# A change to a kernel

A Trainium2 kernel in raw Bass. Each change is traced through the code before it is run; then its result is given, and at the end why.

## The inputs

From the reference program:

~~~python
kernel_name = 'mk_xattn_ffn_d2_seqx_r8_34bc14'
~~~

The reference program's inputs, by name, type and shape:

~~~text
x: float32 [1, 1024, 128]
ctx_1024: float32 [1, 6404, 128]
mask_BxS2_ik0: int32 [1, 6404]
L0_xattn_Wq: float32 [128, 128]
L0_xattn_bq: float32 [128]
L0_xattn_Wk: float32 [128, 128]
L0_xattn_bk: float32 [128]
L0_xattn_Wv: float32 [128, 128]
L0_xattn_bv: float32 [128]
L0_ffn_norm_scale: float32 [128]
L0_ffn_wg: float32 [128, 16]
L0_ffn_bg: float32 [16]
L0_ffn_w1: float32 [16, 128, 256]
L0_ffn_b1: float32 [16, 256]
L0_ffn_w2: float32 [16, 128, 128]
L0_ffn_b2: float32 [16, 128]
L1_xattn_ln_l_w: float32 [128]
L1_xattn_ln_l_b: float32 [128]
L1_xattn_ln_c_w: float32 [128]
L1_xattn_ln_c_b: float32 [128]
L1_xattn_Wq: float32 [128, 1024]
L1_xattn_Wkv: float32 [128, 2048]
L1_xattn_Wo: float32 [1024, 128]
L1_xattn_bo: float32 [128]
L1_ffn_Wg: float32 [128, 8]
L1_ffn_We: float32 [8, 128, 128]
~~~

## The kernel

This version passes the check below. Parts that the changes do not touch are left out, as marked.

~~~python
import math
from contextlib import ExitStack
import concourse.bass as bass
from concourse import mybir
F32 = mybir.dt.float32
F16 = mybir.dt.float16
BF16 = mybir.dt.bfloat16
I32 = mybir.dt.int32
ALU = mybir.AluOpType
ACT = mybir.ActivationFunctionType
AX = mybir.AxisListType
P = 128
SQ = 1024
QT = SQ // P
SK = 6404
KT = -(-SK // P)
KC = -(-SK // 512)
KT4 = 4 * KC
KPAD = KT4 * P
LAST = SK - (KT - 1) * P
D = 128
H = 16
W0 = 8
QUADS = H // 4
D1 = 64
VW = 2 * D1 + 1
# ... lines 27 to 29 left out
E0 = 16
# ... lines 31 to 33 left out
EPS = 1e-5
LIMIT = 7.0
ALPHA = 1.702
MASKED = -10000.0
NO_KEY = -30000.0
CLIP = 11.0
SA = 16.0
SW = 256.0
SCORE = SA * SA
MASK_ROW = 24
MAX_ROW = 25
EXP_HI = math.exp(CLIP + SHIFT1)
EXP_LO = math.exp(-CLIP + SHIFT1)
WINDOW = 4
SPREAD = -MASKED - 200.0
ENTRY_SPREAD = 0.98 * SPREAD / 2 * SCORE / W0
C_ID = 0
C_ROWSEL = C_ID + P
C_NLOW_K = C_ROWSEL + 4
C_NLOW_Q = C_NLOW_K + 1
C_ADD_K = C_NLOW_Q + 1
C_ADD_Q = C_ADD_K + 1
C_MASKROW = C_ADD_Q + 1
C_TRI = C_MASKROW
C_LN = C_TRI + E0 * E0
C_VROW = C_LN + 4
C_N = C_VROW + 1
EW = 3 * P + 2
ARENA = 39984
W1_AT = 18240
PROJ = 3 * KC + 2
AHEAD = 3
def build(nc, x, ctx, ctx_t, mask, consts, mask_sel, w0, b0, bv0, norm_scale, wg0, bg0, ew0, b2,
          ln1, w1, wo, bo, wg1, we1, out):
    with ExitStack() as stack:
        def sb(name, shape, dt):
            return stack.enter_context(nc.sbuf_tensor(name, shape, dt))
        def psum(name, shape, dt):
            return stack.enter_context(nc.psum_tensor(name, shape, dt))
        def sem(name):
            return stack.enter_context(nc.semaphore(name))
# ... lines 75 to 82 left out
        class Region:
            def __init__(self, of, at=0):
                self.of, self.at = of, at
            def take(self, n, dt=F32):
                words = n if dt in (F32, I32) else -(-n // 2)
                v = self.of[:, self.at:self.at + words]
                self.at += words
                return v if dt == F32 else v.bitcast(dt)
# ... lines 91 to 125 left out
        h0 = xhat
        r = Region(arena)
        fT = r.take(SQ)
        ewb = r.take(2 * EW).rearrange("p (b n) -> p b n", b=2)
        fab = r.take(4 * SQ)
        fa, fb, fsig, fs = (fab[:, i * SQ:(i + 1) * SQ] for i in range(4))
        xn = r.take(QT * D).rearrange("p (t d) -> p t d", d=D)
        gT = r.take(SQ)[0:E0, :]
        b2s = r.take(D)[0:E0, :]
# ... lines 135 to 153 left out
        q1_hi = r.take(2 * SQ, F16).rearrange("p (b n) -> p b n", b=2)
# ... lines 155 to 157 left out
        proj_f = r.take(4 * 256).rearrange("p (b n) -> p b n", b=4)
# ... lines 159 to 163 left out
        k1 = r.take(2 * KPAD, F16).rearrange("p (b n) -> p b n", b=2)
# ... lines 165 to 167 left out
        v1 = [v1a, v1b]
# ... lines 169 to 208 left out
        def rowsel(j):
            return cst[:, C_ROWSEL + j:C_ROWSEL + j + 1]
        S = psum("S", [P, 2, SQ], F32)
        A = psum("A", [P, 4, 512], F32)
        S4 = S[:, :, :].rearrange("p b (c n) -> p (b c) n", n=512)
        T4 = A[:, :, :]
# ... lines 215 to 220 left out
        ld_w0 = sem("ld_w0")
        ld_b0 = sem("ld_b0")
        ld_ffn0 = sem("ld_ffn0")
        ld_ew = [sem("ld_ew0"), sem("ld_ew1")]
        ld_w1 = sem("ld_w1")
        ld_end = sem("ld_end")
        stored = sem("stored")
# ... lines 228 to 278 left out
        proj_read = sem("proj_read")
# ... lines 280 to 286 left out
        b2_ready = sem("b2_ready")
        ffn_base = sem("ffn_base")
        h_ready = sem("h_ready")
        a_ready = sem("a_ready")
        h_read = sem("h_read")
        sig_ready = sem("sig_ready")
        glu_done = sem("glu_done")
        s_ready = sem("s_ready")
        y_ready = sem("y_ready")
# ... lines 296 to 304 left out
        PIECE = KPAD // 4
        block = stack.enter_context(nc.Block())
        @block.sync
        def _(sp):
            sp.dma_start(cst[:, :], consts).then_inc(ld_cst, 16)
            sp.dma_start(xres[:, :, :], x.rearrange("(t p) d -> p t d", p=P)).then_inc(ld_x, 16)
            full = (KT - 1) * P
            sp.dma_start(c_raw[:, 0:KT - 1, :], ctx[0:full, :].rearrange("(t p) d -> p t d", p=P)).then_inc(ld_ctx, 16)
            sp.wait_ge(raw_zeroed, 1)
            sp.dma_start(c_raw[0:LAST, KT - 1, :], ctx[full:SK, :]).then_inc(ld_ctx, 16)
            sp.wait_ge(attn0_done, 1)
            for dst, src in ((b2s, b2), (nscale, norm_scale), (wg0s, wg0), (bg0s, bg0)):
                sp.dma_start(dst, src).then_inc(ld_ffn0, 16)
            sp.dma_start(w1f, w1).then_inc(ld_w1, 16)
            sp.dma_start(ln1s, ln1).then_inc(ld_w1, 16)
            for b in range(2):
                sp.dma_start(ewb[:, b, :], ew0[b, :, :]).then_inc(ld_ew[b], 16)
            with sp.Fori(0, E0 // 2 - 1) as i:
                for b in range(2):
                    sp.wait_ge(y_ready, 2 * i + b + 1)
                    sp.dma_start(ewb[:, b, :], ew0[2 * i + 2 + b, :, :]).then_inc(ld_ew[b], 16)
            sp.wait_ge(w1_split, 1)
            for dst, src in ((wos, wo), (we1s, we1), (bo1, bo), (wg1s, wg1)):
                sp.dma_start(dst, src).then_inc(ld_end, 16)
            sp.wait_ge(out_ready, 1)
            sp.dma_start(out.rearrange("(t p) d -> p t d", p=P), xres[:, :, :]).then_inc(stored, 16)
            sp.wait_ge(stored, 16)
        @block.gpsimd
        def _(pool):
            steps = [0]
            def step(ins):
                steps[0] += 1
                ins.then_inc(pool_step, 1)
                pool.wait_ge(pool_step, steps[0])
            nc.gpsimd.memset(c_raw[:, KT - 1:KT4, :], 0.0).then_inc(raw_zeroed, 1)
            pool.wait_ge(w0_split, 2)
            nc.gpsimd.memset(v0[:, :, :, 2 * W0:VW0], 1.0).then_inc(v0_ones, 1)
# ... lines 342 to 346 left out
            def low(n, o, f, h):
                pool.wait_ge(proj_done, n + 3)
                pool.wait_ge(proj_read, n + 2)
                nc.gpsimd.tensor_tensor(o, f, h, ALU.subtract).then_inc(proj_done, 1)
            def slots1(h, b, c, u, first=None, last=False):
                n = h * PROJ + 3 * c + (2 if first is None else first)
                flat = proj_f.rearrange("p b n -> p (b n)")
                if u < 2:
                    k = k1[D1:P, b, bass.ds(512 * c + 256 * u, 256)]
                    low(n + u, k, proj_f[D1:P, u, :], k)
                elif u == 2 and not last:
                    v = v1[b][:, bass.ds(4 * c, 4), :]
                    low(n + 2, v[:, :, 0:D1], proj_f[:, 2, :].rearrange("p (t w) -> p t w", w=D1), v[:, :, D1:2 * D1])
                elif u == 2:
                    v = v1[b][:, 4 * c:4 * c + 2, :]
                    pool.wait_ge(proj_done, n + 5)
                    pool.wait_ge(proj_read, n + 4)
                    nc.gpsimd.tensor_tensor(v[:, :, 0:D1], proj_f[:, 2, 0:2 * D1].rearrange("p (t w) -> p t w", w=D1),
                                            v[:, :, D1:2 * D1], ALU.subtract).then_inc(v1_last, 1)
                    pool.wait_ge(v1_last, h + 1)
                    v = v1[b][0:LAST, 4 * c + 2, :]
                    nc.gpsimd.tensor_tensor(v[:, 0:D1], proj_f[0:LAST, 2, 2 * D1:3 * D1], v[:, D1:2 * D1],
                                            ALU.subtract).then_inc(proj_done, 1)
                elif first is not None:
                    q = slice(first * 512, first * 512 + 512)
                    low(n + 3, q1_lo[:, b, q], flat[:, 0:512], q1_hi[:, b, q])
            def output1(h):
# ... lines 374 to 383 left out
                nc.gpsimd.tensor_tensor(o1[:, :, bass.ds(D1 * h, D1)], acc_s,
                                        rec.unsqueeze(2).to_broadcast([P, QT, D1]), ALU.mult).then_inc(head_done, 1)
            def projections1(h, b, out_head=None):
                for c in range(2):
                    for u in range(4):
# ... lines 389 to 407 left out
        def act_sqrt(act, n, std, var):
            act.wait_ge(var_ready, n)
            nc.scalar.activation(std, var, ACT.Sqrt).then_inc(std_ready, 1)
        @block.scalar
        def _(act):
            for dst, src, s in ((w0f, w0, ld_w0), (b0s, b0, ld_b0), (bvs, bv0, ld_b0),
                                (mask_i, mask, ld_mask), (msel_f, mask_sel, ld_mask), (cT, ctx_t, ld_ctx_t)):
                act.dma_start(dst, src).then_inc(s, 16)
            act_sqrt(act, 1, xstd, xvar)
            act.wait_ge(hatT_ready, 1)
            nc.scalar.activation(xT_hi, S[:, 0, :], ACT.Copy, scale=SA).then_inc(hatT_copied, 1)
            act.wait_ge(ld_ctx_t, 16)
            for i in range(4):
                nc.scalar.activation(cT_hi[:, i * PIECE:(i + 1) * PIECE], cT[:, i * PIECE:(i + 1) * PIECE],
                                     ACT.Copy, scale=SA).then_inc(cT_hi_ready, 1)
            act_sqrt(act, 2, cstd, cvar)
            act.sem_inc(yf_ready, 2)
            def scaled(c, b):
                act.wait_ge(tr_done, c + 3)
                act.wait_ge(cn_done, c + 1)
                nc.scalar.activation(yf[:, b, :], S4[:, b, :], ACT.Identity, bias=ln1c[:, 3:4],
                                     scale=ln1c[:, 2:3]).then_inc(yf_ready, 1)
            with act.Fori(0, KC // 2) as i:
                for b in range(2):
# ... lines 432 to 434 left out
            with act.Fori(0, KC) as c:
                for g in range(QUADS):
                    act.wait_ge(k0_psum, 4 * c + g + 1)
                    act.wait_ge(k0_done, 4 * c + g + 1)
                    nc.scalar.activation(kf[:, g, :], S4[:, g, :], ACT.Identity, bias=qkcol[:, QUADS + g:QUADS + g + 1],
                                         scale=1.0 / SW).then_inc(k0_f, 1)
                for u in range(4):
                    act.wait_ge(v0_psum, 4 * c + u + 1)
                    nc.scalar.activation(v0[:, 4 * c + u, :, W0:2 * W0],
                                         T4[:, u, 0:D].rearrange("p (h w) -> p h w", w=W0),
                                         ACT.Copy, scale=1.0 / SW).then_inc(v0_hi, 1)
            for g in range(QUADS):
                act.wait_ge(q0_psum, g + 1)
# ... lines 448 to 451 left out
                nc.scalar.activation(probs[:, g % 2, :], S[:, g % 2, :], ACT.Identity, bias=qkcol[:, g:g + 1],
                                     scale=SA / (SA * SW * math.sqrt(W0))).then_inc(q0_f, 1)
            nc.scalar.preload_act_table(ACT.Exp)
            act.sem_inc(exp_done[0], 2)
            def attention0(C0, NC):
                act.wait_ge(mx_read, 4 * NC * H + 4)
                act.wait_ge(maxT_read, 8)
                with act.Fori(0, NC * H) as n:
                    for u in range(4):
                        g = 4 * n + u
                        act.wait_ge(scores_ready[0], g + 1)
                        act.wait_ge(pv_done[0], g + 1)
                        nc.scalar.activation(probs0[u], S[:, u % 2, :], ACT.Exp, scale=1.0 / SCORE)\
                            .then_inc(exp_done[0], 1)
# ... lines 466 to 476 left out
            act.wait_ge(gateT_ready, 1)
            nc.scalar.copy(gT, S[0:E0, 0, :]).then_inc(gateT_copied, 1)
            nc.scalar.preload_act_table(ACT.Sigmoid)
            act.sem_inc(sig_ready, 1)
            with act.Fori(0, E0) as e:
                act.wait_ge(a_ready, e + 1)
                act.wait_ge(s_ready, e + 1)
                nc.scalar.activation(fsig, fa, ACT.Sigmoid, scale=ALPHA).then_inc(sig_ready, 1)
            act_sqrt(act, 5, xstd, xvar)
            act_sqrt(act, 6, xstd, xvar)
            act.wait_ge(hatT_ready, 3)
            nc.scalar.activation(probs[:, 0, :], S[:, 0, :], ACT.Identity, bias=ln1c[:, 1:2],
                                 scale=ln1c[:, 0:1]).then_inc(latf_ready, 1)
            nc.scalar.preload_act_table(ACT.Exp)
            def evacuate(n, out_hi, scale, width, at, rows=P):
                act.wait_ge(proj_psum, n + 1)
                src = T4[0:rows, 3, 0:width]
                f = proj_f[0:rows, :, :].rearrange("p b n -> p (b n)")[:, at:at + width]
                nc.scalar.activation(out_hi, src if len(out_hi.shape) == 2 else src.rearrange(
                    "p (t w) -> p t w", w=D1), ACT.Copy, scale=scale).then_inc(proj_hi, 1)
                nc.scalar.activation(f, src, ACT.Copy, scale=scale).then_inc(proj_read, 1)
            def k1_slot(n, c, half, b):
                act.wait_ge(proj_done, n + 3 - half)
                evacuate(n, k1[:, b, bass.ds(512 * c + 256 * half, 256)], 1.0 / SW, 256, 256 * half)
            def v1_slot(n, c, b, last):
                act.wait_ge(proj_done, n + 1)
                if not last:
                    evacuate(n, v1[b][:, bass.ds(4 * c, 4), D1:2 * D1], 1.0 / SW, 4 * D1, 512)
                    return
                act.wait_ge(proj_psum, n + 1)
                o = v1[b]
                nc.scalar.activation(o[:, 4 * c:4 * c + 2, D1:2 * D1], T4[:, 3, 0:2 * D1].rearrange(
                    "p (t w) -> p t w", w=D1), ACT.Copy, scale=1.0 / SW)
                nc.scalar.activation(o[0:LAST, 4 * c + 2, D1:2 * D1], T4[0:LAST, 3, 2 * D1:3 * D1], ACT.Copy,
                                     scale=1.0 / SW).then_inc(proj_hi, 1)
                nc.scalar.activation(proj_f[:, 2, 0:3 * D1], T4[:, 3, 0:3 * D1], ACT.Copy,
                                     scale=1.0 / SW).then_inc(proj_read, 1)
            def q1_slot(n, half, b):
                act.wait_ge(proj_done, n + 3)
                evacuate(n, q1_hi[:, b, half * 512:half * 512 + 512], 1.0 / SW, 512, 0)
            def slots1(h, b, c, u, first=None, last=False):
                n = h * PROJ + 3 * c + (2 if first is None else first)
                if u < 2:
                    k1_slot(n + u, c, u, b)
                elif u == 2:
                    v1_slot(n + 2, c, b, last)
                elif first is not None:
                    q1_slot(n + 3, first, b)
            def exp1(g, u):
                act.wait_ge(scores_ready[1], g + 1)
                act.wait_ge(pv_done[1], g + 1)
                nc.scalar.activation(probs1[u % 4], S[:, u % 2, :], ACT.Exp, bias=shift1,
                                     scale=1.0 / (SCORE * math.sqrt(D1))).then_inc(exp_done[1], 1)
            def copy_sums(h):
                act.wait_ge(pv_done[1], (h + 1) * KT4 + 4)
                act.wait_ge(head_done, h + 1)
                for k in range(3):
                    q = slice(3 * k, min(3 * k + 3, QT))
                    w = (q.stop - q.start) * VW
                    last = nc.scalar.copy(acc_f[:, q, :], T4[:, k, 0:w].rearrange("p (q w) -> p q w", w=VW))
                last.then_inc(acc_copied, 1)
            def head1(h, hb, first_head=False, last_head=False):
                def chunk(c, first=None, last=False):
                    for u in range(4):
                        if first == 0 and u == 0 and not first_head:
                            copy_sums(h - 1)
                        if not last_head:
                            slots1(h + 1, 1 - hb, c, u, first, last)
                        if not (last and last_head and u >= 4 - AHEAD):
                            exp1(h * KT4 + 4 * c + u + AHEAD, u + AHEAD)
                chunk(0, 0)
                chunk(1, 1)
                with act.Fori(2, KC - 1) as c:
                    chunk(c)
                chunk(KC - 1, last=True)
            act.sem_inc(exp_done[1], 2)
            act.wait_ge(v1_const, 1)
            for c in range(2):
                for u in range(4):
                    slots1(0, 0, c, u, c)
            with act.Fori(2, KC - 1) as c:
                for u in range(3):
                    slots1(0, 0, c, u)
            for u in range(3):
                slots1(0, 0, KC - 1, u, last=True)
            for u in range(AHEAD):
                exp1(u, u)
            head1(0, 0, first_head=True)
# ... lines 565 to 580 left out
        def _(pe):
            def transposes(n, src, dst):
                pe.wait_ge(hat_ready, n)
                for t in range(QT):
                    last = nc.tensor.transpose(dst[:, t * P:(t + 1) * P], src[:, t, :], ident)
                last.then_inc(hatT_ready, 1)
            def split_product(o, l_hi, l_lo, r_hi, r_lo, **kw):
                nc.tensor.matmul(o, l_hi, r_hi, start=True, stop=False, **kw)
                nc.tensor.matmul(o, l_lo, r_hi, start=False, stop=False, **kw)
                return nc.tensor.matmul(o, l_hi, r_lo, start=False, stop=True, **kw)
# ... lines 591 to 594 left out
            def ctx_transposes(c, b):
                pe.wait_ge(xb_ready, c + 1)
                pe.wait_ge(yf_ready, c + 1)
                for u in range(4):
                    last = nc.tensor.transpose(S4[:, b, u * P:(u + 1) * P], xb[:, b, u * P:(u + 1) * P], ident)
                last.then_inc(tr_done, 1)
# ... lines 601 to 636 left out
            def hi(p, q):
                return p[:, q * P:(q + 1) * P].bitcast(BF16)[:, 1::2]
# ... lines 639 to 658 left out
                def scores0(g, u, quad, h, t):
                    pe.wait_ge(exp_done[0], g + 1)
                    for half in range(2):
                        last = nc.tensor.matmul(S[:, u % 2, half * 512:half * 512 + 512], ks[:, quad, bass.ds(P * t, P)],
                                                qz[:, h, half * 512:half * 512 + 512], start=True, stop=True)
                    last.then_inc(scores_ready[0], 1)
                def pv0(g, u, h, t, a):
                    pe.wait_ge(low_ready[0], g + 1)
                    for q in range(QT):
                        o = T4[:, a, q * VW0:(q + 1) * VW0]
                        nc.tensor.matmul(o, hi(probs0[u], q), v0[:, t, h, 0:VW0], start=False, stop=False,
                                         skip_group_check=True)
                        last = nc.tensor.matmul(o[:, W0:VW0], plow0[u % 2][:, q * P:(q + 1) * P], v0[:, t, h, W0:VW0],
                                                start=False, stop=False, skip_group_check=True)
                    last.then_inc(pv_done[0], 1)
# ... lines 674 to 682 left out
                        def chunk(c, last):
                            for u in range(4):
                                g = 4 * (h * NC + c) + u
                                t = 4 * (C0 + c) + u
                                if not last or u < 4 - AHEAD:
                                    scores0(g + AHEAD, u + AHEAD, quad, h, t + AHEAD)
                                elif j < 3 or not last_quad:
                                    scores0(g + AHEAD, u + AHEAD, quad + (j == 3), h + 1, 4 * C0 + u + AHEAD - 4)
                                if not last and u == 0:
                                    pe.wait_ge(acc_zero, h + 1)
                                pv0(g, u, h, t, j % 2)
# ... lines 694 to 719 left out
            last.then_inc(b2_ready, 1)
            def expert_h(e, b, i):
                pe.wait_ge(ld_ew[b], 16 * i + 16)
                pe.wait_ge(h_read, e + 1)
                for ab in range(2):
                    for half in range(2):
                        n = slice(half * 512, half * 512 + 512)
                        last = nc.tensor.matmul(S[:, ab, n], ewb[:, b, ab * P:(ab + 1) * P], fT[:, n],
                                                start=True, stop=True)
                last.then_inc(h_ready, 1)
            def expert_y(e, b):
                pe.wait_ge(s_ready, e + 2)
                pe.wait_ge(y_added, e + 1)
                for t in range(QT):
                    last = nc.tensor.matmul(T4[:, t // 4, (t % 4) * P:(t % 4 + 1) * P], fs[:, t * P:(t + 1) * P],
                                            ewb[:, b, 2 * P:3 * P], start=True, stop=True)
                last.then_inc(y_ready, 1)
            expert_h(0, 0, 0)
            with pe.Fori(0, E0 // 2 - 1) as i:
                expert_h(2 * i + 1, 1, i)
                expert_y(2 * i, 0)
                expert_h(2 * i + 2, 0, i + 1)
                expert_y(2 * i + 1, 1)
            expert_h(E0 - 1, 1, E0 // 2 - 1)
            expert_y(E0 - 2, 0)
            expert_y(E0 - 1, 1)
            transposes(3, xn, S[:, 0, :])
            pe.wait_ge(w1_split, 1)
            pe.wait_ge(hatT_copied, 5)
            pe.wait_ge(v1_const, 1)
            bank = T4[:, 3, :]
            def k1_slot(h, n, c, half):
                pe.wait_ge(proj_read, n + 1)
                k = bass.ds(512 * c + 256 * half, 256)
                split_product(bank[:, 0:256], wk1_hi[:, h, :], wk1_lo[:, h, :], cn_hi[:, k], cn_lo[:, k])\
                    .then_inc(proj_psum, 1)
            def v1_slot(h, n, c, last):
                pe.wait_ge(proj_read, n + 1)
                for u in range(3 if last else 4):
                    t = bass.ds(512 * c + P * u, P)
                    o = bank[:, u * D1:(u + 1) * D1]
                    nc.tensor.matmul(o, cn_hi[:, t], wv1_hi[:, h, :], start=(u == 0), stop=False, skip_group_check=True)
                    nc.tensor.matmul(o, cn_hi[:, t], wv1_lo[:, h, :], start=False, stop=False, skip_group_check=True)
                    end = nc.tensor.matmul(o, cn_lo[:, t], wv1_hi[:, h, :], start=False, stop=True,
                                           skip_group_check=True)
                end.then_inc(proj_psum, 1)
            def q1_slot(h, n, half):
                pe.wait_ge(proj_read, n + 1)
                k = slice(half * 512, half * 512 + 512)
                split_product(bank, wq1_hi[:, h, :], wq1_lo[:, h, :], lat_hi[:, k], lat_lo[:, k])\
                    .then_inc(proj_psum, 1)
            def slots1(h, c, u, first=None, last=False):
                n = h * PROJ + 3 * c + (2 if first is None else first)
                if u < 2:
                    k1_slot(h, n + u, c, u)
                elif u == 2:
                    v1_slot(h, n + 2, c, last)
                elif first is not None:
                    q1_slot(h, n + 3, first)
            def scores1(g, u, hb, t):
                pe.wait_ge(exp_done[1], g + 1)
                for half in range(2):
                    n = slice(half * 512, half * 512 + 512)
                    k = k1[:, hb, bass.ds(P * t, P)]
                    nc.tensor.matmul(S[:, u % 2, n], k, q1_hi[:, hb, n], start=True, stop=False)
                    last = nc.tensor.matmul(S[:, u % 2, n], k, q1_lo[:, hb, n], start=False, stop=True)
                last.then_inc(scores_ready[1], 1)
            def pv1(g, u, hb, t, first):
                pe.wait_ge(low_ready[1], g + 1)
                for q in range(QT):
                    at = (q % 3) * VW
                    o = T4[:, q // 3, at:at + VW]
                    nc.tensor.matmul(o, hi(probs1[u], q), v1[hb][:, t, 0:VW], start=(first and q % 3 == 0),
                                     stop=False, skip_group_check=True)
                    last = nc.tensor.matmul(o[:, D1:VW], plow1[u % 2][:, q * P:(q + 1) * P], v1[hb][:, t, D1:VW],
                                            start=False, stop=False, skip_group_check=True)
                last.then_inc(pv_done[1], 1)
            def head1(h, hb, first_head=False, last_head=False):
                def chunk(c, first=None, last=False):
                    for u in range(4):
                        t = 4 * c + u
                        if not last_head:
                            slots1(h + 1, c, u, first, last)
                        if not last or u < 4 - AHEAD:
                            scores1(h * KT4 + t + AHEAD, u + AHEAD, hb, t + AHEAD)
                        elif not last_head:
                            pe.wait_ge(proj_done, (h + 1) * PROJ + 8 + 3)
                            scores1(h * KT4 + t + AHEAD, u + AHEAD, 1 - hb, u + AHEAD - 4)
                        if first == 0 and u == 0:
                            pe.wait_ge(proj_done, (h + 1) * PROJ + 3)
                            if not first_head:
                                pe.wait_ge(acc_copied, h)
                        pv1(h * KT4 + t, u, hb, t, first == 0 and u == 0)
                chunk(0, 0)
                chunk(1, 1)
                with pe.Fori(2, KC - 1) as c:
                    chunk(c)
                chunk(KC - 1, last=True)
            pe.sem_inc(pv_done[1], 4)
            for c in range(2):
                for u in range(4):
                    slots1(0, c, u, c)
            with pe.Fori(2, KC - 1) as c:
                for u in range(3):
                    slots1(0, c, u)
            for u in range(3):
                slots1(0, KC - 1, u, last=True)
            pe.wait_ge(proj_done, 8 + 3)
            for u in range(AHEAD):
                scores1(u, u, 0, u)
# ... lines 830 to 864 left out
        def _(dve):
            steps = [0]
            norms = [0]
            def step(ins):
                steps[0] += 1
                ins.then_inc(dve_step, 1)
                dve.wait_ge(dve_step, steps[0])
            def finish_stats(st, tmp, mean, var):
                step(nc.vector.tensor_tensor(mean, st[:, :, 1], st[:, :, 4], ALU.add))
                step(nc.vector.tensor_tensor(tmp, st[:, :, 1], st[:, :, 4], ALU.subtract))
                step(nc.vector.tensor_scalar(mean, mean, 0.5, None, ALU.mult))
                step(nc.vector.tensor_scalar(tmp, tmp, 0.5, None, ALU.mult))
                step(nc.vector.tensor_tensor(tmp, tmp, tmp, ALU.mult))
                step(nc.vector.tensor_tensor(var, st[:, :, 2], st[:, :, 5], ALU.add))
                step(nc.vector.tensor_scalar(var, var, 1.0 / D, EPS, ALU.mult, ALU.add))
                return nc.vector.tensor_tensor(var, var, tmp, ALU.add)
            def row_stats(src):
                for t in range(QT):
                    last = nc.vector.bn_stats(bst[:, t, :], src[:, t, :])
                step(last)
            def rsqrt_var(ins, std, out_rstd):
                norms[0] += 1
                ins.then_inc(var_ready, 1)
                dve.wait_ge(std_ready, norms[0])
                step(nc.vector.reciprocal(out_rstd, std))
            def layer_norm(src, dst, ready=None):
                row_stats(src)
                rsqrt_var(finish_stats(bst, stat[:, 0:QT], xmean, xvar), xstd, xrstd)
                for t in range(QT):
                    last = nc.vector.tensor_scalar(dst[:, t, :], src[:, t, :], xmean[:, t:t + 1], xrstd[:, t:t + 1],
                                                   ALU.subtract, ALU.mult)
                if ready:
                    last.then_inc(ready, 1)
                else:
                    step(last)
# ... lines 900 to 929 left out
            def normalized(c, b):
                dve.wait_ge(tr_done, c + 1)
                for u in range(4):
                    t = 4 * c + u
                    last = nc.vector.tensor_scalar(xb[:, b, u * P:(u + 1) * P], c_raw[:, t, :], cmean[:, bass.ds(t, 1)],
                                                   crstd[:, bass.ds(t, 1)], ALU.subtract, ALU.mult)
                last.then_inc(xb_ready, 1)
            def split(c, b):
                n = bass.ds(512 * c, 512)
                dve.wait_ge(yf_ready, c + 3)
                nc.vector.tensor_copy(cn_hi[:, n], yf[:, b, :]).then_inc(cn_hi_ready, 1)
                dve.wait_ge(cn_hi_ready, c + 1)
                nc.vector.tensor_tensor(cn_lo[:, n], yf[:, b, :], cn_hi[:, n], ALU.subtract).then_inc(cn_done, 1)
# ... lines 943 to 1031 left out
                def low0(g, u):
                    dve.wait_ge(exp_done[0], g + 3)
                    dve.wait_ge(pv_done[0], g + 3)
                    nc.vector.tensor_tensor(plow0[u % 2], probs0[u], probs0[u].bitcast(BF16)[:, 1::2], ALU.subtract)\
                        .then_inc(low_ready[0], 1)
                def lows0(h, c):
                    for u in range(4):
                        low0(4 * (h * NC + c) + u, u)
# ... lines 1040 to 1052 left out
                def head0(h, a, last_head=False):
                    with dve.Fori(1, NC) as c:
                        lows0(h, c)
                    if not last_head:
                        lows0(h + 1, 0)
                    output0(h, a)
# ... lines 1059 to 1087 left out
            step(nc.vector.tensor_tensor(xres[:, :, :], xres[:, :, :], xhat[:, :, :], ALU.add))
            def ranks(src, n, rk, buf, k):
                gt = buf[:, 0:QT * n * n].rearrange("p (t e f) -> p t e f", e=n, f=n)
                eq = buf[:, QT * n * n:2 * QT * n * n].rearrange("p (t e f) -> p t e f", e=n, f=n)
# ... lines 1092 to 1119 left out
            step(nc.vector.tensor_tensor(xres[:, :, :], xres[:, :, :], y8, ALU.add))
            dve.sem_inc(h_read, 1)
            dve.sem_inc(y_added, 1)
            dve.sem_inc(s_ready, 1)
            def expert_front(e, b):
                dve.wait_ge(h_ready, e + 1)
                dve.wait_ge(sig_ready, e + 1)
                dve.wait_ge(s_ready, e + 1)
                nc.vector.tensor_scalar(fa, S[:, 0, :], ewb[:, b, 3 * P:3 * P + 1], LIMIT, ALU.add, ALU.min)\
                    .then_inc(a_ready, 1)
                nc.vector.tensor_scalar(fb, S[:, 1, :], ewb[:, b, 3 * P + 1:3 * P + 2], LIMIT, ALU.add, ALU.min)\
                    .then_inc(h_read, 1)
            def expert_back(e):
                dve.wait_ge(h_read, e + 2)
                nc.vector.tensor_scalar(fb, fb, -LIMIT, 1.0, ALU.max, ALU.add).then_inc(glu_done, 1)
                dve.wait_ge(sig_ready, e + 2)
                nc.vector.tensor_tensor(fsig, fsig, fa, ALU.mult).then_inc(glu_done, 1)
                dve.wait_ge(glu_done, 2 * e + 2)
            def expert_s(e):
                nc.vector.tensor_tensor(fs, fsig, fb, ALU.mult).then_inc(s_ready, 1)
            def expert_add(e):
                dve.wait_ge(y_ready, e + 1)
                for t in range(QT):
                    last = nc.vector.scalar_tensor_tensor(out=xres[:, t, :], in0=y8[:, t, :],
                                                          scalar=gate[:, t, bass.ds(e, 1)], in1=xres[:, t, :],
                                                          op0=ALU.mult, op1=ALU.add)
                last.then_inc(y_added, 1)
            expert_front(0, 0)
            expert_back(0)
            expert_s(0)
            expert_front(1, 1)
            expert_add(0)
            expert_back(1)
            expert_s(1)
            with dve.Fori(1, E0 // 2) as i:
                for b in range(2):
                    e = 2 * i + b
                    expert_front(e, b)
                    expert_add(e - 1)
                    expert_back(e)
                    expert_s(e)
            expert_add(E0 - 1)
            dve.wait_ge(y_added, E0 + 1)
            layer_norm(xres, xhat)
            layer_norm(xhat, xn, hat_ready)
            dve.wait_ge(hat_ready, 3)
            dve.wait_ge(hatT_ready, 3)
            nc.vector.memset(v1[0], 0.0)
            step(nc.vector.memset(v1[1], 0.0))
            nc.vector.memset(shift1, SHIFT1)
            for b in range(2):
                nc.vector.memset(v1[b][:, 0:KT - 1, 2 * D1:VW], 1.0)
# ... lines 1172 to 1178 left out
            def clip(g, u):
                dve.wait_ge(exp_done[1], g + 3)
                nc.vector.tensor_scalar(probs1[u % 4], probs1[u % 4], EXP_HI, EXP_LO, ALU.min, ALU.max)\
                    .then_inc(clipped, 1)
            def low1(g, u):
                dve.wait_ge(clipped, g + 1)
                dve.wait_ge(pv_done[1], g + 3)
                nc.vector.tensor_tensor(plow1[u % 2], probs1[u], probs1[u].bitcast(BF16)[:, 1::2], ALU.subtract)\
                    .then_inc(low_ready[1], 1)
            def head1(h, first_head=False, last_head=False):
                def chunk(c, last=False):
                    for u in range(4):
                        g = h * KT4 + 4 * c + u
                        if not (last and last_head and u == 3):
                            clip(g + 1, u + 1)
                        low1(g, u)
                chunk(0)
                if not first_head:
                    reciprocals(h - 1)
                with dve.Fori(1, KC - 1) as c:
                    chunk(c)
                chunk(KC - 1, True)
            def reciprocals(h):
                dve.wait_ge(acc_copied, h + 1)
                nc.vector.tensor_scalar(rec, acc_f[:, :, 2 * D1], SA, None, ALU.mult).then_inc(acc_rec, 1)
                dve.wait_ge(acc_rec, 2 * h + 1)
                nc.vector.reciprocal(rec, rec).then_inc(acc_rec, 1)
# ... lines 1206 to 1244 left out
def kernel(**inputs):
# ... lines 1246 to 1250 left out
    def rows0(w):
        t = np.zeros((D, H, 4, W0), f32)
        t[:, :, 0:3, :] = w.T.reshape(D, H, 1, W0)
        return t.reshape(D, H * 32)
    def col0(b):
        t = np.zeros((H, 4, W0), f32)
        t[:, 0:3, :] = b.reshape(H, 1, W0)
        return t.reshape(QUADS, P).T
    def twice(w):
        t = np.zeros((D, H, 2, D1), f32)
        t[...] = w.reshape(D, H, 1, D1)
        return t.reshape(D, H * 2 * D1)
    def bcast(v):
        return np.broadcast_to(v, (P, v.shape[-1]))
# ... lines 1265 to 1313 left out
    args = {k: nc.dram_tensor(f"in_{k}", v.shape, mybir.dt.from_np(v.dtype), kind="ExternalInput").ap()
            for k, v in arrays.items()}
    out = nc.dram_tensor("out_x", (SQ, D), F32, kind="ExternalOutput").ap()
# ... lines 1317 to 1320 left out
~~~

## The check

Each version is built for the chip and then run in the instruction-level simulator with its race detector on. The run must end, and the outputs must be finite and agree with the reference within bounds. A version can fail by a data race, a semaphore race, a deadlock, NaN or inf, wrong values, a read of memory that it has not written, or a refusal by the build. The simulator fills memory that was never written with NaN and refuses most reads of bytes that still belong to an earlier tile.

## Change 1, to the kernel above

~~~diff
--- before.py
+++ after.py
@@ -59,6 +59,7 @@
 C_VROW = C_LN + 4
 C_N = C_VROW + 1
 EW = 3 * P + 2
+EWBUF = 4
 ARENA = 39984
 W1_AT = 18240
 PROJ = 3 * KC + 2
@@ -126,9 +127,10 @@
         h0 = xhat
         r = Region(arena)
         fT = r.take(SQ)
-        ewb = r.take(2 * EW).rearrange("p (b n) -> p b n", b=2)
-        fab = r.take(4 * SQ)
-        fa, fb, fsig, fs = (fab[:, i * SQ:(i + 1) * SQ] for i in range(4))
+        ewb = r.take(EWBUF * EW).rearrange("p (b n) -> p b n", b=EWBUF)
+        fab = r.take(7 * SQ)
+        fa, fb, fsig = ([fab[:, (2 * i + j) * SQ:(2 * i + j + 1) * SQ] for j in range(2)] for i in range(3))
+        fs = fab[:, 6 * SQ:7 * SQ]
         xn = r.take(QT * D).rearrange("p (t d) -> p t d", d=D)
         gT = r.take(SQ)[0:E0, :]
         b2s = r.take(D)[0:E0, :]
@@ -221,7 +223,7 @@
         ld_w0 = sem("ld_w0")
         ld_b0 = sem("ld_b0")
         ld_ffn0 = sem("ld_ffn0")
-        ld_ew = [sem("ld_ew0"), sem("ld_ew1")]
+        ld_ew = [sem(f"ld_ew{b}") for b in range(EWBUF)]
         ld_w1 = sem("ld_w1")
         ld_end = sem("ld_end")
         stored = sem("stored")
@@ -287,7 +289,9 @@
         b2_ready = sem("b2_ready")
         ffn_base = sem("ffn_base")
         h_ready = sem("h_ready")
+        a_raw = sem("a_raw")
         a_ready = sem("a_ready")
+        b_ready = sem("b_ready")
         h_read = sem("h_read")
         sig_ready = sem("sig_ready")
         glu_done = sem("glu_done")
@@ -315,14 +319,14 @@
             sp.wait_ge(attn0_done, 1)
             for dst, src in ((b2s, b2), (nscale, norm_scale), (wg0s, wg0), (bg0s, bg0)):
                 sp.dma_start(dst, src).then_inc(ld_ffn0, 16)
+            for b in range(EWBUF):
+                sp.dma_start(ewb[:, b, :], ew0[b, :, :]).then_inc(ld_ew[b], 16)
             sp.dma_start(w1f, w1).then_inc(ld_w1, 16)
             sp.dma_start(ln1s, ln1).then_inc(ld_w1, 16)
-            for b in range(2):
-                sp.dma_start(ewb[:, b, :], ew0[b, :, :]).then_inc(ld_ew[b], 16)
-            with sp.Fori(0, E0 // 2 - 1) as i:
-                for b in range(2):
-                    sp.wait_ge(y_ready, 2 * i + b + 1)
-                    sp.dma_start(ewb[:, b, :], ew0[2 * i + 2 + b, :, :]).then_inc(ld_ew[b], 16)
+            with sp.Fori(0, E0 // EWBUF - 1) as i:
+                for b in range(EWBUF):
+                    sp.wait_ge(y_ready, EWBUF * i + b + 1)
+                    sp.dma_start(ewb[:, b, :], ew0[EWBUF * i + EWBUF + b, :, :]).then_inc(ld_ew[b], 16)
             sp.wait_ge(w1_split, 1)
             for dst, src in ((wos, wo), (we1s, we1), (bo1, bo), (wg1s, wg1)):
                 sp.dma_start(dst, src).then_inc(ld_end, 16)
@@ -477,51 +481,60 @@
             act.wait_ge(gateT_ready, 1)
             nc.scalar.copy(gT, S[0:E0, 0, :]).then_inc(gateT_copied, 1)
             nc.scalar.preload_act_table(ACT.Sigmoid)
-            act.sem_inc(sig_ready, 1)
-            with act.Fori(0, E0) as e:
-                act.wait_ge(a_ready, e + 1)
-                act.wait_ge(s_ready, e + 1)
-                nc.scalar.activation(fsig, fa, ACT.Sigmoid, scale=ALPHA).then_inc(sig_ready, 1)
+            with act.Fori(0, E0 // EWBUF) as i:
+                for b in range(EWBUF):
+                    e = EWBUF * i + b
+                    act.wait_ge(h_ready, e + 1)
+                    act.wait_ge(glu_done, e + 1)
+                    nc.scalar.activation(fa[b % 2], S[:, 0, :], ACT.Identity, bias=ewb[:, b, 3 * P:3 * P + 1])\
+                        .then_inc(a_raw, 1)
+                    act.wait_ge(s_ready, e + 1)
+                    nc.scalar.activation(fb[b % 2], S[:, 1, :], ACT.Identity, bias=ewb[:, b, 3 * P + 1:3 * P + 2])\
+                        .then_inc(h_read, 1)
+                    act.wait_ge(a_ready, e + 1)
+                    nc.scalar.activation(fsig[b % 2], fa[b % 2], ACT.Sigmoid, scale=ALPHA).then_inc(sig_ready, 1)
             act_sqrt(act, 5, xstd, xvar)
             act_sqrt(act, 6, xstd, xvar)
             act.wait_ge(hatT_ready, 3)
             nc.scalar.activation(probs[:, 0, :], S[:, 0, :], ACT.Identity, bias=ln1c[:, 1:2],
                                  scale=ln1c[:, 0:1]).then_inc(latf_ready, 1)
             nc.scalar.preload_act_table(ACT.Exp)
-            def evacuate(n, out_hi, scale, width, at, rows=P):
+            def evacuate(n, out_hi, scale, width, at, bank, rows=P):
                 act.wait_ge(proj_psum, n + 1)
-                src = T4[0:rows, 3, 0:width]
+                src = T4[0:rows, bank, 0:width]
                 f = proj_f[0:rows, :, :].rearrange("p b n -> p (b n)")[:, at:at + width]
                 nc.scalar.activation(out_hi, src if len(out_hi.shape) == 2 else src.rearrange(
                     "p (t w) -> p t w", w=D1), ACT.Copy, scale=scale).then_inc(proj_hi, 1)
                 nc.scalar.activation(f, src, ACT.Copy, scale=scale).then_inc(proj_read, 1)
-            def k1_slot(n, c, half, b):
+            def k1_slot(n, c, half, b, bank):
                 act.wait_ge(proj_done, n + 3 - half)
-                evacuate(n, k1[:, b, bass.ds(512 * c + 256 * half, 256)], 1.0 / SW, 256, 256 * half)
-            def v1_slot(n, c, b, last):
+                evacuate(n, k1[:, b, bass.ds(512 * c + 256 * half, 256)], 1.0 / SW, 256, 256 * half,
+                         bank)
+            def v1_slot(n, c, b, last, bank):
                 act.wait_ge(proj_done, n + 1)
                 if not last:
-                    evacuate(n, v1[b][:, bass.ds(4 * c, 4), D1:2 * D1], 1.0 / SW, 4 * D1, 512)
+                    evacuate(n, v1[b][:, bass.ds(4 * c, 4), D1:2 * D1], 1.0 / SW, 4 * D1, 512, bank)
                     return
                 act.wait_ge(proj_psum, n + 1)
                 o = v1[b]
-                nc.scalar.activation(o[:, 4 * c:4 * c + 2, D1:2 * D1], T4[:, 3, 0:2 * D1].rearrange(
+                nc.scalar.activation(o[:, 4 * c:4 * c + 2, D1:2 * D1], T4[:, bank, 0:2 * D1].rearrange(
                     "p (t w) -> p t w", w=D1), ACT.Copy, scale=1.0 / SW)
-                nc.scalar.activation(o[0:LAST, 4 * c + 2, D1:2 * D1], T4[0:LAST, 3, 2 * D1:3 * D1], ACT.Copy,
+                nc.scalar.activation(o[0:LAST, 4 * c + 2, D1:2 * D1], T4[0:LAST, bank, 2 * D1:3 * D1], ACT.Copy,
                                      scale=1.0 / SW).then_inc(proj_hi, 1)
-                nc.scalar.activation(proj_f[:, 2, 0:3 * D1], T4[:, 3, 0:3 * D1], ACT.Copy,
+                nc.scalar.activation(proj_f[:, 2, 0:3 * D1], T4[:, bank, 0:3 * D1], ACT.Copy,
                                      scale=1.0 / SW).then_inc(proj_read, 1)
-            def q1_slot(n, half, b):
+            def q1_slot(n, half, b, bank):
                 act.wait_ge(proj_done, n + 3)
-                evacuate(n, q1_hi[:, b, half * 512:half * 512 + 512], 1.0 / SW, 512, 0)
-            def slots1(h, b, c, u, first=None, last=False):
+                evacuate(n, q1_hi[:, b, half * 512:half * 512 + 512], 1.0 / SW, 512, 0, bank)
+            def slots1(h, b, c, u, first=None, last=False, early=False):
                 n = h * PROJ + 3 * c + (2 if first is None else first)
+                bank = 3 - u if early else 3
                 if u < 2:
-                    k1_slot(n + u, c, u, b)
+                    k1_slot(n + u, c, u, b, bank)
                 elif u == 2:
-                    v1_slot(n + 2, c, b, last)
+                    v1_slot(n + 2, c, b, last, bank)
                 elif first is not None:
-                    q1_slot(n + 3, first, b)
+                    q1_slot(n + 3, first, b, bank)
             def exp1(g, u):
                 act.wait_ge(scores_ready[1], g + 1)
                 act.wait_ge(pv_done[1], g + 1)
@@ -553,12 +566,12 @@
             act.wait_ge(v1_const, 1)
             for c in range(2):
                 for u in range(4):
-                    slots1(0, 0, c, u, c)
+                    slots1(0, 0, c, u, c, early=True)
             with act.Fori(2, KC - 1) as c:
                 for u in range(3):
-                    slots1(0, 0, c, u)
+                    slots1(0, 0, c, u, early=True)
             for u in range(3):
-                slots1(0, 0, KC - 1, u, last=True)
+                slots1(0, 0, KC - 1, u, last=True, early=True)
             for u in range(AHEAD):
                 exp1(u, u)
             head1(0, 0, first_head=True)
@@ -728,33 +741,40 @@
                                                 start=True, stop=True)
                 last.then_inc(h_ready, 1)
             def expert_y(e, b):
-                pe.wait_ge(s_ready, e + 2)
+                pe.wait_ge(s_ready, e + 3)
                 pe.wait_ge(y_added, e + 1)
                 for t in range(QT):
                     last = nc.tensor.matmul(T4[:, t // 4, (t % 4) * P:(t % 4 + 1) * P], fs[:, t * P:(t + 1) * P],
                                             ewb[:, b, 2 * P:3 * P], start=True, stop=True)
                 last.then_inc(y_ready, 1)
             expert_h(0, 0, 0)
-            with pe.Fori(0, E0 // 2 - 1) as i:
-                expert_h(2 * i + 1, 1, i)
-                expert_y(2 * i, 0)
-                expert_h(2 * i + 2, 0, i + 1)
-                expert_y(2 * i + 1, 1)
-            expert_h(E0 - 1, 1, E0 // 2 - 1)
-            expert_y(E0 - 2, 0)
-            expert_y(E0 - 1, 1)
+            with pe.Fori(0, E0 // EWBUF - 1) as i:
+                for b in range(EWBUF):
+                    e = EWBUF * i + b
+                    expert_h(e + 1, (b + 1) % EWBUF, i + (b + 1) // EWBUF)
+                    expert_y(e, b)
+            for b in range(EWBUF):
+                e = E0 - EWBUF + b
+                if b < EWBUF - 1:
+                    expert_h(e + 1, b + 1, E0 // EWBUF - 1)
+                expert_y(e, b)
             transposes(3, xn, S[:, 0, :])
             pe.wait_ge(w1_split, 1)
             pe.wait_ge(hatT_copied, 5)
             pe.wait_ge(v1_const, 1)
-            bank = T4[:, 3, :]
-            def k1_slot(h, n, c, half):
-                pe.wait_ge(proj_read, n + 1)
+            def free_bank(n, u, early):
+                if not early:
+                    pe.wait_ge(proj_read, n + 1)
+                elif not isinstance(n, int) or n >= 3:
+                    pe.wait_ge(proj_read, n - 1)
+                return T4[:, 3 - u if early else 3, :]
+            def k1_slot(h, n, c, half, early):
+                bank = free_bank(n, half, early)
                 k = bass.ds(512 * c + 256 * half, 256)
                 split_product(bank[:, 0:256], wk1_hi[:, h, :], wk1_lo[:, h, :], cn_hi[:, k], cn_lo[:, k])\
                     .then_inc(proj_psum, 1)
-            def v1_slot(h, n, c, last):
-                pe.wait_ge(proj_read, n + 1)
+            def v1_slot(h, n, c, last, early):
+                bank = free_bank(n, 2, early)
                 for u in range(3 if last else 4):
                     t = bass.ds(512 * c + P * u, P)
                     o = bank[:, u * D1:(u + 1) * D1]
@@ -763,19 +783,19 @@
                     end = nc.tensor.matmul(o, cn_lo[:, t], wv1_hi[:, h, :], start=False, stop=True,
                                            skip_group_check=True)
                 end.then_inc(proj_psum, 1)
-            def q1_slot(h, n, half):
-                pe.wait_ge(proj_read, n + 1)
+            def q1_slot(h, n, half, early):
+                bank = free_bank(n, 3, early)
                 k = slice(half * 512, half * 512 + 512)
                 split_product(bank, wq1_hi[:, h, :], wq1_lo[:, h, :], lat_hi[:, k], lat_lo[:, k])\
                     .then_inc(proj_psum, 1)
-            def slots1(h, c, u, first=None, last=False):
+            def slots1(h, c, u, first=None, last=False, early=False):
                 n = h * PROJ + 3 * c + (2 if first is None else first)
                 if u < 2:
-                    k1_slot(h, n + u, c, u)
+                    k1_slot(h, n + u, c, u, early)
                 elif u == 2:
-                    v1_slot(h, n + 2, c, last)
+                    v1_slot(h, n + 2, c, last, early)
                 elif first is not None:
-                    q1_slot(h, n + 3, first)
+                    q1_slot(h, n + 3, first, early)
             def scores1(g, u, hb, t):
                 pe.wait_ge(exp_done[1], g + 1)
                 for half in range(2):
@@ -818,12 +838,12 @@
             pe.sem_inc(pv_done[1], 4)
             for c in range(2):
                 for u in range(4):
-                    slots1(0, c, u, c)
+                    slots1(0, c, u, c, early=True)
             with pe.Fori(2, KC - 1) as c:
                 for u in range(3):
-                    slots1(0, c, u)
+                    slots1(0, c, u, early=True)
             for u in range(3):
-                slots1(0, KC - 1, u, last=True)
+                slots1(0, KC - 1, u, last=True, early=True)
             pe.wait_ge(proj_done, 8 + 3)
             for u in range(AHEAD):
                 scores1(u, u, 0, u)
@@ -1120,23 +1140,20 @@
             step(nc.vector.tensor_tensor(xres[:, :, :], xres[:, :, :], y8, ALU.add))
             dve.sem_inc(h_read, 1)
             dve.sem_inc(y_added, 1)
-            dve.sem_inc(s_ready, 1)
-            def expert_front(e, b):
-                dve.wait_ge(h_ready, e + 1)
+            dve.sem_inc(s_ready, 2)
+            dve.sem_inc(glu_done, 2)
+            def expert_clips(e, b):
+                dve.wait_ge(a_raw, e + 1)
+                nc.vector.tensor_scalar(fa[b], fa[b], LIMIT, None, ALU.min).then_inc(a_ready, 1)
+                dve.wait_ge(h_read, e + 2)
+                nc.vector.tensor_scalar(fb[b], fb[b], LIMIT, -LIMIT, ALU.min, ALU.max).then_inc(b_ready, 1)
+            def expert_s(e, b):
                 dve.wait_ge(sig_ready, e + 1)
-                dve.wait_ge(s_ready, e + 1)
-                nc.vector.tensor_scalar(fa, S[:, 0, :], ewb[:, b, 3 * P:3 * P + 1], LIMIT, ALU.add, ALU.min)\
-                    .then_inc(a_ready, 1)
-                nc.vector.tensor_scalar(fb, S[:, 1, :], ewb[:, b, 3 * P + 1:3 * P + 2], LIMIT, ALU.add, ALU.min)\
-                    .then_inc(h_read, 1)
-            def expert_back(e):
-                dve.wait_ge(h_read, e + 2)
-                nc.vector.tensor_scalar(fb, fb, -LIMIT, 1.0, ALU.max, ALU.add).then_inc(glu_done, 1)
-                dve.wait_ge(sig_ready, e + 2)
-                nc.vector.tensor_tensor(fsig, fsig, fa, ALU.mult).then_inc(glu_done, 1)
-                dve.wait_ge(glu_done, 2 * e + 2)
-            def expert_s(e):
-                nc.vector.tensor_tensor(fs, fsig, fb, ALU.mult).then_inc(s_ready, 1)
+                nc.vector.tensor_tensor(fsig[b], fsig[b], fa[b], ALU.mult).then_inc(glu_done, 1)
+                dve.wait_ge(glu_done, e + 3)
+                dve.wait_ge(b_ready, e + 1)
+                nc.vector.scalar_tensor_tensor(out=fs, in0=fb[b], scalar=1.0, in1=fsig[b], op0=ALU.add, op1=ALU.mult)\
+                    .then_inc(s_ready, 1)
             def expert_add(e):
                 dve.wait_ge(y_ready, e + 1)
                 for t in range(QT):
@@ -1144,28 +1161,25 @@
                                                           scalar=gate[:, t, bass.ds(e, 1)], in1=xres[:, t, :],
                                                           op0=ALU.mult, op1=ALU.add)
                 last.then_inc(y_added, 1)
-            expert_front(0, 0)
-            expert_back(0)
-            expert_s(0)
-            expert_front(1, 1)
+            expert_clips(0, 0)
+            expert_s(0, 0)
+            expert_clips(1, 1)
             expert_add(0)
-            expert_back(1)
-            expert_s(1)
+            expert_s(1, 1)
             with dve.Fori(1, E0 // 2) as i:
                 for b in range(2):
                     e = 2 * i + b
-                    expert_front(e, b)
+                    expert_clips(e, b)
                     expert_add(e - 1)
-                    expert_back(e)
-                    expert_s(e)
+                    expert_s(e, b)
             expert_add(E0 - 1)
             dve.wait_ge(y_added, E0 + 1)
             layer_norm(xres, xhat)
             layer_norm(xhat, xn, hat_ready)
             dve.wait_ge(hat_ready, 3)
             dve.wait_ge(hatT_ready, 3)
-            nc.vector.memset(v1[0], 0.0)
-            step(nc.vector.memset(v1[1], 0.0))
+            nc.vector.memset(v1[0][:, KT - 1:KT4, :], 0.0)
+            step(nc.vector.memset(v1[1][:, KT - 1:KT4, :], 0.0))
             nc.vector.memset(shift1, SHIFT1)
             for b in range(2):
                 nc.vector.memset(v1[b][:, 0:KT - 1, 2 * D1:VW], 1.0)
~~~

### Trace

1. The diff, in order.
- `EWBUF = 4`. `ewb` grows from 2 to 4 slots of 386 words, and `fab` from 4 to 7 SQ. `fa`, `fb` and `fsig` become pairs; `fs` is `fab[6*SQ:7*SQ]`. Everything later in that region moves.
- Semaphores: four `ld_ew`, plus `a_raw` and `b_ready`.
- SP: the `ew0` loads are four deep and precede `w1f`.
- ACT: it evacuates S with biases into `fa`/`fb` and increments `a_raw` and `h_read`. The initial `sig_ready` increment is gone.
- ACT and PE: head-0 projections use T4 bank `3 - u` when `early`.
- PE: the expert loop is unrolled by four, and `s_ready` is waited at e+3.
- DVE: it clips in place, forms `fs` in one fused instruction, and starts `s_ready` and `glu_done` at 2.
- DVE: the v1 zeroing shrinks to tiles `KT-1:KT4`.

2. Arena. The printed takes before the omitted lines were 1024+772+4096+1024+1024+128 = 8068 words. They are now 1024+1544+7168+1024+1024+128 = 11912. `ARENA` is 39984 and `W1_AT` is 18240, so 6328 words remain below `W1_AT` if the region begins at 0. Lines 135 to 153 are left out, so the exact total cannot be formed. The enlarged loads follow `sp.wait_ge(attn0_done, 1)`. The printed takes do not reach `W1_AT`; what follows them stays open.

3. Does every expert get its weights? Initially slots 0..3 hold experts 0..3. SP runs i = 0, 1, 2 and loads 4i+4+b. At i=0, b=0 it waits `y_ready` 1 and loads expert 4; at i=2, b=3 it waits 12 and loads 15. Each `ld_ew` ends at 64.
 PE at i=0 runs h(1, slot 1, 16), y0, h2, y1, h3, y2, then h(4, slot 0, i+1), which waits 32. At i=2, b=3 it runs h(12, slot 0, 3), which waits 64. The tail runs h13, h14 and h15 with 64, and y12..y15. Each is done once.
 Could a load replace a bias while ACT reads it? y(e) waits `s_ready` e+3, which follows DVE's `a_ready` and `b_ready` work on both biased results. `y_ready` therefore covers the bias reads as well. ACT's bias read follows `h_ready`, which PE raises after its own `ld_ew` wait.

4. S reuse. PE waits `h_read` e+1 before h(e). DVE supplies 1, and ACT adds one per expert after its read of S[:,1]. For h1 the count 2 means fb(0) is complete. Does that also cover the earlier read of S[:,0]? It is an older ACT instruction, and the Trainium skill states that ScalarE is strict FIFO; the increment sits on the later activation. The order of the two reads holds, and PE cannot pass on the first alone.
 Two engines now increment `h_read`. Can ACT meet PE's first wait? ACT's first increment needs `h_ready` 1, which itself follows that wait, so only DVE's increment can meet it. The final S reads precede DVE's `h_read` 17, then `hat_ready`, then the last transposes.

5. Pair reuse by counts. After expert j, `glu_done` and `s_ready` are both j+3.
 - ACT at e=0 and e=1 needs 1 and 2; both start at 2.
 - At e=2, writing `fa[0]` needs `glu_done` 3, so the product of expert 0 has read it. That product followed `sig_ready` 1, so the sigmoid read is past too.
 - Writing `fb[0]` needs `s_ready` 3, so the fused read is past. The same wait protects `fsig[0]`.
 - At e=15 both waits are 16, which is expert 13 complete.
 ACT `b%2` over four and DVE `b` over two both equal e mod 2.

6. DVE's own dependencies. The clip of `fa` waits `a_raw` e+1 and the clip of `fb` waits `h_read` e+2. For e=0 the latter is 2, met by ACT's own increment. The product waits `sig_ready` e+1, and ACT raised that only after `a_ready`, so the clipped value has landed. The fused instruction waits `glu_done` e+3 and `b_ready` e+1. These matter because the Trainium skill, on the Vector engine's DRAIN, says it does not make a same-engine read after write safe. Both waits name the right producer.
 Is `fs` overwritten while y(e-1) reads it? `expert_add(e - 1)` stands before `expert_s(e)` and waits `y_ready` e. The last add waits 16.

7. Arithmetic. Before: min(a+bias,7), sigmoid(1.702a)·a, times (clamp(b)+1). Now the bias comes through Identity, then min; b is clipped to [-7,7]; the fused form is (fb+1)·fsig. It is the same function. The PSUM inputs go to ScalarE and the other operands are SBUF fp32, all from partition 0.

8. Is there a cycle? h0; ACT fa0 and fb0; DVE clips 0; sigmoid 0; s0; y0 needs `s_ready` 3. PE h1 needs `h_read` 2, already given. DVE clips(1) needs a_raw 2 and `h_read` 3, which ACT gives after sigmoid 0. Then add(0), s1, and y1 with `y_added` 2. For h4, PE needs the expert 4 load, which needs y0; y0 precedes h4. In the middle, h12 needs the load after y8, already issued. SP later waits `w1_split`, whose inputs were queued before the refill loop. No cycle appears.

9. Early projection banks. Slots 0..7 use banks 3,2,1,0,3,2,1,0. From c=2, slots 8,9,10 use 3,2,1, and 11 uses 3 again. The old wait of n+1 for slot n makes `proj_read` j+2 after slot j is read.
 - Slot 3: wait 2, bank 0, not used by slots 0..2.
 - Slot 4: wait 3 = slot 1 read; its bank was slot 0's.
 - Slot 8: wait 7 = slot 5 read; its bank was slot 4's.
 - Slot 11: wait 10 = slot 8 read, exactly the reuse.
 - Chunk 12: slots 38,39,40 wait 37,38,39 = slots 35,36,37 read, again exact.
 ACT takes the same `3 - u`; with `u` in half, 2 or 3 the banks agree. The last-chunk v1 reads bank 1 in all three activations, and the full read carries `proj_read`, behind the others in FIFO.
 Slots 0..2 have no bank wait. Of their banks 3, 2 and 1, only bank 1 last held `expert_y` output, read by `expert_add(15)` before `hat_ready` 3; PE is also past `v1_const` and `hatT_copied` 5. Whatever gave the initial `proj_read` count is left out, but no bank data here depends on it.

10. Leaving the early phase. Head 0's first side slot is n=41, not early, and waits `proj_read` 42 = slot 40 read. It precedes `pv1(0)`, which starts banks 0..2. All ScalarE reads of those banks are therefore past. Accumulation restarts with `start` at q = 0, 3, 6, one per bank. The Trainium skill says that clears the bits of the whole bank in the written quadrants, so leftovers of the projections do not add. SBUF slots `proj_f` keep their old `proj_done` waits.

11. v1 zeroing. KT=51, KT4=52, LAST=4. Chunks 0..11 write high and low halves of tiles 0..47; the last writes 48 and 49 fully, and rows 0..3 of 50. The ones column is set for 0..49. Tiles 50 and 51 are exactly those still zeroed; tile 50's ones handling is in omitted lines. Every column 0..128 of tiles 0..49 has a writer before pv1, and `proj_done` waits cover both halves. No NaN hole appears.

12. No fault follows from the printed lines. The riskiest new access is PE rewriting a projection bank at distance three, closed by `pe.wait_ge(proj_read, n - 1)`. Next is `fa` being rewritten two experts later, closed by `act.wait_ge(glu_done, e + 1)`. What stays open is the omitted arena layout and any omitted use of `fa` as a single tensor. The forecast is a pass.

Verdict before the run: it passes the check (chance of passing: 87 in 100).

### Result

The version failed with a semaphore race.

~~~text
SemaphoreRace: PE (I-8547) waits for semaphore $170 proj_read >= 2, which can be met by DVE (I-14487) (incremented it to 1), Activation (I-1102) (incremented it to 2) and also by Activation (I-1102) (incremented it to 2), Activation (I-1106) (incremented it to 3): on hardware the wait may pass after either.
~~~

## Trying a fix

PE waits for `proj_read` >= 2. The count 2 is meant to be one increment by DVE (I-14487), in a left-out line, plus one by Activation (I-1102). It can equally be Activation's I-1102 and I-1106, without DVE. The wait is `pe.wait_ge(proj_read, n - 1)` at n = 3; I-1102 and I-1106 are then the reads of slots 0 and 1. Before the change, slot 0 waited for `n + 1` = 1, so DVE's increment preceded the first `proj_psum`, and with it every increment by Activation. The condition `n >= 3` in `free_bank` leaves slots 0 to 2 without a wait, so nothing printed orders DVE's increment before Activation's. Step 9 looked only at bank data. Pool's `proj_read` waits in `low` rest on the same order. A repair must have PE take count 1 once before slot 0, which restores the order for both waiters and leaves the distance of three intact.

~~~diff
--- before.py
+++ after.py
@@ -763,4 +763,5 @@
             pe.wait_ge(hatT_copied, 5)
             pe.wait_ge(v1_const, 1)
+            pe.wait_ge(proj_read, 1)
             def free_bank(n, u, early):
                 if not early:
~~~

Only DVE can meet the new wait, because Activation's first increment needs slot 0's `proj_psum`. At >= 2 the counted pair is then DVE and I-1102, and I-1106 follows I-1102 on Activation. The original PE waited for the same count before the same slot, so a new deadlock is unlikely. The left-out arena layout, moved by the larger `ewb` and `fab`, remains the main risk of a second, hidden fault. Chance of passing: 88 in 100.

The patched version passed the check.

The run confirms that one wait for count 1 ahead of slot 0 removes the race, and that the moved arena, left open in the forecast, fails nothing in this check; the patched version was not run on a chip. The patch cures the fault. The try's "must" is too strong: by the same rule, an ACT wait for count 1 before its first increment would also order DVE's increment first (not run). The patch gives up only PE's freedom to start slot 0 before DVE's increment, and the early projections keep their distance of three. The printed lines show no other place to mend.

## Why change 1 failed

The rule that decides the case is settled from the tools' source. For a wait for at least a count, an increment that it did not count is safe when it is ordered after the wait, or after the increments that the wait counted. Once ACT's two increments can fill the count, DVE's is the uncounted one, and it is ordered after neither.

What protected these lines before the change was slot 0's `pe.wait_ge(proj_read, n + 1)`. ACT's `evacuate` needs `proj_psum` 1 before its first increment, so only DVE could meet that wait.

For the banks the mix-up is harmless by count: without DVE's increment, `n - 1` means that slot n - 2 is read, which is stricter than the needed n - 3 or n - 4. What DVE's increment otherwise announces is not printed, so harm on a chip stays unclear (not run).

The trace in hindsight. Step 9 closed "Slots 0..2 have no bank wait" with "no bank data here depends on it". It checked the contents of the banks, but not which increments can meet the next wait. Its arithmetic, "makes `proj_read` j+2 after slot j is read", assumed that the initial increment had already arrived.

The printed code gave reason to ask. No printed line gives an initial increment, so it had to stand in a left-out line, possibly on a third engine, and the old slot 0 was the place that waited for it. The message names DVE. Step 4 asked about exactly this for `h_read` and its two incrementing engines; step 9 did not ask it for `proj_read`.

Step 12's "No fault follows from the printed lines" and its forecast of a pass rest on that gap: it lists the wait `n - 1` as what closes the bank reuse, without asking which increments can meet it.

To carry over. When a change drops the first waits on a semaphore that one engine primes and another then counts up, check that the priming increment is still ordered before the counting ones, or that no wait can be met without it. Do this even where the guarded buffer is free.
